# A change to a kernel

A Trainium2 kernel in raw Bass. Each change is traced through the code before it is run; then its result is given, and at the end why.

## The inputs

From the reference program:

~~~python
kernel_name = 'mk_vit_tower_cls_d1_tok_img768_r4_7d6f1a'
~~~

The reference program's inputs, by name, type and shape:

~~~text
x: float32 [16, 3, 96, 96]
cls_tok: float32 [1, 1, 192]
L0_tok_ln_gamma: float32 [3840]
L0_tok_ln_beta: float32 [3840]
L0_tok_W: float32 [3840, 192]
L0_tok_b: float32 [192]
L0_attn_w_q: float32 [192, 192]
L0_attn_b_q: float32 [192]
L0_attn_w_k: float32 [192, 192]
L0_attn_b_k: float32 [192]
L0_attn_w_v: float32 [192, 192]
L0_attn_b_v: float32 [192]
L0_attn_w_o: float32 [192, 192]
L0_attn_b_o: float32 [192]
L0_attn_bias_table: float32 [257, 12]
L0_ffn_router_w: float32 [192, 8]
L0_ffn_w_gate: float32 [8, 192, 192]
L0_ffn_w_up: float32 [8, 192, 192]
L0_ffn_w_down: float32 [8, 192, 192]
L0_ffn_ws_gate: float32 [192, 768]
L0_ffn_ws_up: float32 [192, 768]
L0_ffn_ws_down: float32 [768, 192]
L0_ffn_sg_w: float32 [192, 1]
L0_ffn_sg_b: float32 [1]
~~~

## The kernel

This version passes the check below. Parts that the changes do not touch are left out, as marked.

~~~python
from contextlib import ExitStack
import concourse.bass as bass
from concourse import mybir
F32 = mybir.dt.float32
F16 = mybir.dt.float16
ALU = mybir.AluOpType
ACT = mybir.ActivationFunctionType
AX = mybir.AxisListType
P = 128
IMAGES, POSITIONS, D = 16, 37, 192
N = IMAGES * POSITIONS
HALF = N // 2
TILES = 5
NPAD = TILES * P
REST = N - 4 * P
PATCH_DIM = 16 * 16 * 15
EPS = 1e-5
INNER, RING, RK = 6, 2, 96
CHUNKS = INNER + RING
SHIFTS = 5
HEADS, HD = 12, 16
GROUPS, LANES = 3, 4
BLOCK = GROUPS * POSITIONS
QROWS = 64 + POSITIONS
PAIRS = IMAGES // 2
VW = GROUPS * HD + GROUPS
QC, KC, VC, OC, RC = 0, 384, 768, 960, 1152
AW = RC + 9
CROWS = 97
EXPERTS, HID, SHARED = 8, 192, 768
FT = (SHARED + EXPERTS * HID) // P
ST = SHARED // P
PIECES = 3
PT_ = FT // PIECES
SX, SW, SPIX, SPW, SK, SQ, SP_, SV, SCTX, SH = 64.0, 64.0, 16.0, 256.0, 16.0, 4.0, 256.0, 16.0, 16.0, 16.0
XW = SX * SW
GATE_STEP = 6
CONSTS = 128 + 2 * CHUNKS + 1 + D + GROUPS + EXPERTS
# ... lines 39 to 43 left out
def kq_product(f):
    half, r = divmod(f, 6)
# ... lines 46 to 48 left out
def vit_kernel(nc, x_inner, x_ring, w_inner, w_ring, gb, consts, j_rev, ind, tok_b, cls, tab,
               aw_a, aw_b, aw_c, f_a, f_b, f_d, gate_rows, out):
    with ExitStack() as ctx:
        def sb(name, shape, dt=F32):
            return ctx.enter_context(nc.sbuf_tensor(name, shape, dt))
        def sem(name):
            return ctx.enter_context(nc.semaphore(name))
        PS = ctx.enter_context(nc.psum_tensor("PS", [P, 8, 512], F32))
        xs = sb("xs", [P, CHUNKS * N])
        xsv = xs[:, :].rearrange("p (c n) -> p c n", c=CHUNKS)
        slab = sb("slab", [P, SHIFTS * INNER * D])
        slabv = slab[:, :].rearrange("p (s c d) -> p s c d", s=SHIFTS, c=INNER)
        wring = sb("wring", [P, RING, D])
        xsq = sb("xsq", [P, 9 * N])
        xsqv = xsq[:, 0:CHUNKS * NPAD].rearrange("p (c n) -> p c n", c=CHUNKS)
        gbs = sb("gbs", [P, 2, SHIFTS * INNER + RING])
        cst = sb("cst", [P, CONSTS])
        ident = cst[:, 0:128]
        cnt = cst[:, 128:136]
        kscale = cst[:, 136:137]
        bmask = cst[:, 137:329]
        bones = cst[:, 329:332]
# ... lines 71 to 81 stand in the diff
        wef = sb("we", [P, CHUNKS * D])
        we = wef[:, :].rearrange("p (c d) -> p c d", c=CHUNKS)
        whl = sb("whl", [P, CHUNKS * (2 * D + 1) // 2])
        WHC = CHUNKS * (D + 1) // 2
        wh = whl[:, 0:WHC].bitcast(F16).rearrange("p (c d) -> p c d", c=CHUNKS)
        wl = whl[:, WHC:].bitcast(F16).rearrange("p (c d) -> p c d", c=CHUNKS)
        jrep = sb("jrep", [QROWS, 6, POSITIONS], F16)
        mkf = sb("mkf", [QROWS, QROWS])
        mksum = sb("mksum", [QROWS, POSITIONS])
        mk = sb("mk", [QROWS, QROWS], F16)
        csum = sb("csum", [P, D])
        small = sb("small", [P, 48, TILES])
        t1 = sb("t1", [P, TILES, D])
        h1 = sb("h1", [P, TILES, D])
        h2 = sb("h2", [P, TILES, D])
        hn = sb("hn", [P, TILES, 256])
# ... lines 98 to 103 left out
        awst = sb("awst", [P, 3, AW])
# ... lines 105 to 134 left out
        def split(p):
            r = (piece0, slab, xsq)[p]
            up = r[:, 0:3 * PC].bitcast(F16).rearrange("p (k g c) -> p k g c", k=3, g=2)
            dn = r[:, 3 * PC:3 * PC + PT_ * D].bitcast(F16).rearrange("p (k f d) -> p k f d", k=2, f=PT_)
            return up[:, 0], up[:, 1], up[:, 2], dn[:, 0], dn[:, 1]
        Gb = xs[:, 0:EXPERTS * N].rearrange("p (e n) -> p e n", e=EXPERTS)
        g8 = whl[:, 0:480].rearrange("p (k t e) -> p k t e", k=12, t=TILES)
        lg = whl[:, 480:525].rearrange("p (t e) -> p t e", t=TILES)
        Gf = whl[:, 525:565].rearrange("p (t e) -> p t e", t=TILES)
        GT = sb("GT", [EXPERTS, NPAD])
        work = vhl[:, 0:7 * HALF].rearrange("p (k n) -> p k n", k=7)
        silu, sgate, hf = work[:, 0:2], work[:, 2:4], work[:, 4:7]
        ABUF = 3
# ... lines 148 to 167 stand in the diff
        def xparts(cols, kc=CROWS):
            return [XAh[:, cols], XAh[:, cols], XB[:, cols], XAl[:, cols], XC[0:kc, cols]]
        def cparts(cols):
            return [CAh[:, cols], CAh[:, cols], CB[:, cols], CAl[:, cols], CC[:, cols]]
        def wparts(c0, c1):
            return [WAh[:, c0:c1], WAl[:, c0:c1], WB[:, c0:c1], WAh[:, c0:c1], WC[:, c0:c1]]
        def pair_cols(C, p, rows):
            c0 = 2 * p * POSITIONS
            return C[0:rows, c0:c0 + 2 * POSITIONS].rearrange("p (b q) -> p b q", b=2)
        def pair_queries(b, pr, k, rows):
            c0 = (2 * pr + k) * QROWS
            return PS[0:rows, b, c0:c0 + 2 * 64].rearrange("p (b q) -> p b q", b=2)[:, :, 0:POSITIONS]
        block = ctx.enter_context(nc.Block())
        @block.sync
        def _(sp):
# ... lines 183 to 208 stand in the diff
                    sp.wait_ge(S["v_fw"], 6)
                if p == 2:
                    sp.wait_ge(S["p_av"], PAIRS)
                cols = slice(p * PC, (p + 1) * PC)
                sa, sbb, sd = stages(p)
                sp.dma_start(sa, f_a[:, :, cols]).then_inc(d_f[p], 16)
                sp.dma_start(sbb, f_b[:, :, cols]).then_inc(d_f[p], 16)
                sp.dma_start(sd, f_d[:, p * PT_:(p + 1) * PT_, :]).then_inc(d_f[p], 16)
            sp.wait_ge(S["a_gt"], 2)
            sp.dma_start(gate_rows[:, :], GT[:, 0:N]).then_inc(d_gt, 16)
            sp.wait_ge(d_gt, 16)
            for e in range(EXPERTS):
                sp.dma_start(Gb[:, e, :], gate_rows[e:e + 1, :].to_broadcast([P, N])).then_inc(d_g[e], 16)
            for t0, t1_ in ((0, 2), (2, 4)):
                sp.wait_ge(S["v_fin"], t1_)
                sp.dma_start(out[t0 * P:t1_ * P, :].rearrange("(t p) d -> p t d", p=P),
                             fin[:, t0:t1_, 0:D]).then_inc(d_out, 16)
            sp.wait_ge(S["v_fin"], TILES)
            sp.dma_start(out[4 * P:N, :], fin[0:REST, 4, 0:D]).then_inc(d_out, 16)
            sp.wait_ge(d_out, 48)
# ... lines 229 to 281 stand in the diff
                   start=(t % 2 == 0), stop=True, skip_group_check=True).then_inc(S["p_bias"], 1)
            def transposes(n, banks, tiles):
                for t in tiles:
                    pe.wait_ge(S["v_hn"], TILES * n + t + 1)
                    oa = PS[:, banks[0], t * P:(t + 1) * P] if t < 3 else PS[:, banks[2], (t - 3) * P:(t - 2) * P]
                    ob = PS[:, banks[1], t * P:(t + 1) * P] if t < 3 else PS[:, banks[2], (t - 1) * P:t * P]
                    nc.tensor.transpose(oa, hn[:, t, 0:P], ident)
                    pe.wait_ge(S["a_dup"], TILES * n + t + 1)
                    nc.tensor.transpose(ob, hn[:, t, P:2 * P], ident).then_inc(S["p_t"], 1)
            transposes(0, (1, 2, 0), range(3))
            def tokens_ready(n, half, k):
                if k in (0, 2):
                    pe.wait_ge(S["a_hi"], 4 * n + 2 * half + (1 if k == 0 else 2))
                if k in (3, 4):
                    pe.wait_ge(S["v_lo"], 4 * n + 2 * half + (1 if k == 3 else 2))
            pe.wait_ge(S["a_aw"], 3)
            pe.wait_ge(S["v_awl"], 2)
            pe.wait_ge(S["g_awl"], 2)
            for f in range(12):
                q, g, half = kq_product(f)
# ... lines 302 to 308 left out
                for i, (w, x) in enumerate(zip(wparts(c0, c0 + P), xparts(cols))):
                    if f in (0, 6):
                        tokens_ready(0, half, i)
                    last = mm(PS[:, 3 + f % 4, 0:HALF], w, x, start=(i == 0), stop=(i == 4))
                last.then_inc(S["p_q" if q else "p_k"], 1)
            def values(i):
# ... lines 315 to 318 left out
                for b in (0, 1):
                    xr = [x[:, (2 * i + b) * BLOCK:(2 * i + b + 1) * BLOCK] for x in (RAh, RAh, RB, RAl, RC_)]
                    for k, (w, x) in enumerate(zip(wparts(VC, VC + D), xr)):
                        last = mm(PS[0:BLOCK, (7, 0, 1, 2)[i % 4], b * D:(b + 1) * D], x, w,
                                  start=(k == 0 and b == 0), stop=(k == 4), skip_group_check=True)
                last.then_inc(S["p_v"], 1)
            def scores(u):
# ... lines 326 to 330 left out
                for pair in range(2):
                    for bi in (0, 1):
                        b = 2 * (2 * u + pair) + bi
                        tok = slice(b * POSITIONS, (b + 1) * POSITIONS)
                        for g in range(GROUPS):
                            for Q in (Q1, Q2):
                                for r in range(LANES):
                                    rows = slice(32 * r, 32 * r + 32)
                                    col = pair * BLOCK + g * POSITIONS
                                    last = mm(PS[64 * bi:64 * bi + POSITIONS, 3 + r, col:col + POSITIONS],
                                              Q[rows, g, tok], KK[rows, g, tok], start=False, stop=(Q is Q2),
                                              skip_group_check=True)
                last.then_inc(S["p_s"], 1)
            def pt(p):
# ... lines 345 to 348 left out
                for r in range(LANES):
                    last = nc.tensor.transpose(PS[0:BLOCK, (7, 0)[p % 2], r * QROWS:(r + 1) * QROWS],
# ... lines 351 to 353 left out
            def av(p):
# ... lines 355 to 361 left out
                for bi in (0, 1):
                    q0, q1 = (0, 64) if bi == 0 else (64, QROWS)
                    for r in range(LANES):
                        c0 = (p % 2) * LANES * VW + r * VW
                        for k, (a, v) in enumerate(((PTh, vh), (PTl, vh), (PTh, vl))):
                            last = mm(PS[q0:q1, 1 if p < 6 else 6, c0:c0 + VW], a[:, p, r, q0:q1], v[:, 2 * p + bi, r, :],
                                      start=(p % 2 == 0 and r == 0 and k == 0), stop=(k == 2),
                                      skip_group_check=True)
# ... lines 370 to 382 left out
            def wo(t):
                need = min(2 * (t + 1), PAIRS)
                pe.wait_ge(S["v_clo"], need)
                tok = slice(t * P, (t + 1) * P)
                for k, (x, w) in enumerate(zip(cparts(tok), wparts(OC, OC + D))):
                    last = mm(PS[:, (3, 3, 4, 4, 5)[t], D * (t % 2):D * (t % 2) + D], x, w,
# ... lines 389 to 428 left out
            def router():
                pe.wait_ge(S["a_hi"], 8)
                pe.wait_ge(S["v_lo"], 8)
                for t in range(TILES):
                    tok = slice(t * P, (t + 1) * P)
                    for k, (x, w) in enumerate(zip(xparts(tok), wparts(RC, RC + 9))):
                        last = mm(PS[:, 7, 9 * t:9 * t + 9], x, w, start=(t == 0 and k == 0), stop=(k == 4),
                                  skip_group_check=True)
                last.then_inc(S["p_r"], 1)
            def gu(i):
                f, half = divmod(i, 2)
# ... lines 440 to 447 left out
                for m in range(2):
# ... lines 449 to 451 left out
                    for k, (w, x) in enumerate(zip(w5, xparts(cols, 64))):
                        if i < 2 and m == 0:
                            tokens_ready(1, i, k)
                        last = mm(PS[:, 3 + 2 * (i % 2) + m, 0:HALF], w, x, start=(k == 0), stop=(k == 4))
                last.then_inc(S["p_gu"], 1)
            def gates(k):
# ... lines 458 to 461 left out
                for t in (range(4) if k == 0 else (4,)):
                    last = nc.tensor.transpose(PS[0:EXPERTS, 7, t % 4 * P:(t % 4 + 1) * P], Gf[:, t, :], ident)
                last.then_inc(S["p_gt"], 1)
            def down(f):
# ... lines 466 to 474 left out
                for t in range(TILES):
                    tok = slice(t * P, (t + 1) * P)
                    o = PS[:, t // 2, D * (t % 2):D * (t % 2) + D]
                    for k, (a, w) in enumerate(((ah, Dh), (al, Dh), (ah, Dl))):
                        last = mm(o, a[:, f % ABUF, tok], w[:, f % PT_, :], start=(f in (0, ST) and t % 2 == 0 and k == 0),
# ... lines 480 to 483 left out
            for f in range(FT + 2):
                for half in range(2):
                    if f < FT:
                        gu(2 * f + half)
                    if 0 <= 2 * f + half - GATE_STEP < 2:
                        gates(2 * f + half - GATE_STEP)
# ... lines 490 to 492 left out
        def _(act):
            A = nc.scalar.activation
            def squares(i):
                act.wait_ge(d_x[i], 16)
                K = P if i < 3 else RK
                for j in (2 * i, 2 * i + 1):
                    A(xsqv[0:K, j, 0:N], xsv[0:K, j, :], ACT.Square,
                      scale=cntroot[0:K, j:j + 1]).then_inc(S["a_xsq"], 1)
            def pixels(i):
                act.wait_ge(d_x[i], 16)
# ... lines 503 to 539 stand in the diff
            def ffn_high(p, q):
                if q == 0:
                    act.wait_ge(d_f[p], 48)
                Ah, _, Bw, Dh, _ = split(p)
                k, m = divmod(q, 2)
# ... lines 545 to 552 stand in the diff
                A(small[:, row + 1, tiles[0]:tiles[-1] + 1], small[:, row, tiles[0]:tiles[-1] + 1],
                  ACT.Sqrt).then_inc(S["a_sqrt"], 1)
            def high_parts(n, banks, part):
                a, b = ((PS[:, banks[0], 0:FRONT], PS[:, banks[1], 0:FRONT]) if part == 0 else
                        (PS[:, banks[2], 0:2 * P], PS[:, banks[2], 2 * P:4 * P]))
                cols = slice(0, FRONT) if part == 0 else slice(FRONT, NPAD)
                act.wait_ge(S["p_t"], TILES * n + (3, 5)[part])
                if n == 1 and part == 0:
                    act.wait_ge(S["p_v"], PAIRS)
                A(XAh[:, cols], a, ACT.Copy, scale=SX).then_inc(S["a_hi"], 1)
                A(XB[:, cols], b, ACT.Copy, scale=SX).then_inc(S["a_hi"], 1)
            def copies(n, tiles):
                for t in tiles:
                    act.wait_ge(S["v_hn"], TILES * n + t + 1)
                    A(hn[:, t, D:256], hn[:, t, P:D], ACT.Copy).then_inc(S["a_dup"], 1)
            def kq_high(f):
                q, g, half = kq_product(f)
# ... lines 570 to 610 left out
            def ctx_high(i):
                act.wait_ge(S["p_ct"], 2 * i + 2)
                for k, C in enumerate((CAh, CB)):
                    for pr in (0, 1):
                        last = A(pair_cols(C, 2 * i + pr, P), pair_queries(2 if i < 3 else 7, pr, k, P), ACT.Copy)
                last.then_inc(S["a_chi"], 2)
            for u in range(4):
                for p in (2 * u, 2 * u + 1):
                    act.wait_ge(S["p_pt"], p + 1)
                    A(PTh[:, p].rearrange("p r q -> p (r q)"), PS[0:BLOCK, (7, 0)[p % 2], 0:LANES * QROWS], ACT.Copy,
                      scale=SP_).then_inc(S["a_pth"], 1)
# ... lines 622 to 645 left out
            def act_high(i):
                f, half = divmod(i, 2)
# ... lines 648 to 651 left out
            def gate_copy(k):
                act.wait_ge(S["p_gt"], k + 1)
                c0, c1 = ((0, 512), (512, NPAD))[k]
                A(GT[:, c0:c1], PS[0:EXPERTS, 7, 0:c1 - c0], ACT.Copy).then_inc(S["a_gt"], 1)
# ... lines 656 to 658 left out
                if i < 2 * FT:
                    silu_step(i)
                if i >= 1:
                    act_high(i - 1)
                if 2 <= i < 6:
                    ffn_high(1, i)
                if i in range(8, 20, 2):
                    ffn_high(2, (i - 8) // 2)
# ... lines 667 to 694 stand in the diff
            pool.wait_ge(S["g_awl"], 2)
            G.memset(vl[:, :, :, :].rearrange("p b r c -> p (b r c)"), 0.0).then_inc(S["g_pad"], 1)
            pool.wait_ge(S["g_pad"], 1)
            for i in range(PAIRS):
                pool.wait_ge(S["a_vh"], i + 2)
                G.tensor_tensor(vl[:, 2 * i:2 * i + 2, :, 0:GROUPS * HD],
                                vm[:, 2 * i:2 * i + 2, :].rearrange("p b (r c) -> p b r c", r=LANES),
                                vh[:, 2 * i:2 * i + 2, :, 0:GROUPS * HD], ALU.subtract).then_inc(S["g_vl"], 1)
            for p in range(PAIRS):
                pool.wait_ge(S["v_cn"], p + 1)
                G.tensor_copy(cn[:, p, D:256], cn[:, p, P:D]).then_inc(S["g_dup"], 1)
            def gated(i):
                f, half = divmod(i, 2)
# ... lines 708 to 713 left out
                G.tensor_tensor(sgate[:, i % 2, :], silu[:, i % 2, :], Gb[:, f_expert(f)[0], cols],
                                ALU.mult).then_inc(S["g_sg"], 1)
            def act_low(i):
                f, half = divmod(i, 2)
                cols = slice(half * HALF, (half + 1) * HALF)
                pool.wait_ge(S["a_ah"], i + 1)
                if half == 0 and f >= ABUF:
                    pool.wait_ge(S["p_dn"], f - ABUF + 1)
                G.tensor_tensor(al[:, f % ABUF, cols], hf[:, i % 3, :], ah[:, f % ABUF, cols],
                                ALU.subtract).then_inc(S["g_al"], 1)
            for i in range(2 * FT):
                if 2 * ST <= i < 2 * FT - 2 and not two_experts(i // 2):
                    gated(i)
                if i >= 1:
                    act_low(i - 1)
# ... lines 729 to 742 stand in the diff
                V.scalar_tensor_tensor(out=xl[0:K, 2 * i:2 * i + 2, 0:N], in0=xsv[0:K, 2 * i:2 * i + 2, :], scalar=SPIX,
                                       in1=xh[0:K, 2 * i:2 * i + 2, 0:N], op0=ALU.mult,
                                       op1=ALU.subtract).then_inc(S["v_xl"], 1)
            dve.wait_ge(d_gb, 16)
            def weights_low(i):
                K = P if i < 3 else RK
                dve.wait_ge(S["a_wh"], i + 1)
# ... lines 750 to 777 stand in the diff
            V.memset(CC[64:CROWS, :], SCTX)
            dve.wait_ge(d_tab, 64)
            dve.wait_ge(S["v_jm"], 1)
            two = (slice(0, POSITIONS), slice(64, QROWS))
            for r in two:
                V.tensor_reduce(mksum[r, :], tabs[r, :, :], AX.X, ALU.add).then_inc(S["v_jm"], 1)
                V.tensor_scalar(jrep[r, :, :], jrev[r, :].unsqueeze(1).to_broadcast([POSITIONS, 6, POSITIONS]),
                                16.0, None, ALU.mult).then_inc(S["v_jr"], 1)
            dve.wait_ge(S["v_jm"], 3)
            for r in two:
                for c0 in (0, 64):
                    V.tensor_scalar(mkf[r, c0:c0 + POSITIONS], mksum[r, :], 16.0 / HEADS, None,
                                    ALU.mult).then_inc(S["v_jm"], 1)
            dve.wait_ge(S["v_jm"], 7)
            for r in two:
                V.tensor_copy(mk[r, :], mkf[r, :]).then_inc(S["v_jm"], 1)
            dve.wait_ge(S["v_jm"], 9)
            V.tensor_tensor(mk[two[1], :], mkf[two[1], :], mk[two[1], :], ALU.subtract).then_inc(S["v_mk"], 1)
            def attention_low(k, c0, c1):
                W, hi, rows = ((WAl, WAh, slice(0, P)), (WB, WB, slice(64, P)))[k]
# ... lines 798 to 805 stand in the diff
                W, hi, st, r0 = (Al, Bw, Dl)[k], (Ah, Bw, Dh)[k], stages(p)[k], (0, 64, 0)[k]
                part = slice(3 * m, 3 * m + 3) if k == 2 else slice(m, m + 1)
                dve.wait_ge(S["a_fw"], 6 * p + q + 1)
                V.scalar_tensor_tensor(out=W[r0:P, part], in0=st[r0:P, part], scalar=SW, in1=hi[r0:P, part],
                                       op0=ALU.mult, op1=ALU.subtract).then_inc(S["v_fw"], 1)
            stat = [0]
            def step(instruction):
                instruction.then_inc(S["v_stat"], 1)
                stat[0] += 1
                dve.wait_ge(S["v_stat"], stat[0])
            def rsqrt(k, scale=1.0):
                row, tiles, ready = NORMS[k]
                v, sd, r, a, b, rs, o = (small[:, row + i, tiles[0]:tiles[-1] + 1] for i in (0, 1, 2, 3, 4, 5, 9))
                assert stat[0] == ready
                dve.wait_ge(S["a_sqrt"], k + 1)
                step(V.reciprocal(r, sd))
                V.tensor_scalar(rs, r, scale, None, ALU.mult)
                step(V.tensor_tensor(a, r, r, ALU.mult))
                step(V.scalar_tensor_tensor(out=b, in0=a, scalar=-0.5, in1=v, op0=ALU.mult, op1=ALU.mult))
                step(V.scalar_tensor_tensor(out=o, in0=b, scalar=1.5, in1=rs, op0=ALU.add, op1=ALU.mult))
# ... lines 826 to 838 stand in the diff
            for t in range(4):
# ... lines 840 to 846 stand in the diff
            centred(4)
            rsqrt(0, 1.0 / (SPIX * SPW))
            bn = [0]
            def residual(n, op, tiles):
                src = (h1, h2)[n]
                for t in tiles:
                    op(t).then_inc(S["v_h"], 1)
                for t in tiles:
                    dve.wait_ge(S["v_h"], TILES * (n + 1) + t + 1)
# ... lines 856 to 866 left out
            def normed(n, tiles):
                src, row = (h1, h2)[n], 10 * (n + 1)
                for t in tiles:
                    V.tensor_scalar(hn[:, t, 0:D], src[:, t, :], mv[:, t, 0:1], small[:, row + 9, t:t + 1],
                                    ALU.subtract, ALU.mult).then_inc(S["v_hn"], 1)
            def low_parts(n, banks, part):
                a, b = ((PS[:, banks[0], 0:FRONT], PS[0:64, banks[1], 0:FRONT]) if part == 0 else
                        (PS[:, banks[2], 0:2 * P], PS[0:64, banks[2], 2 * P:4 * P]))
                cols = slice(0, FRONT) if part == 0 else slice(FRONT, NPAD)
                for k, (dst, src, hi) in enumerate(((XAl[:, cols], a, XAh[:, cols]), (XC[0:64, cols], b, XB[0:64, cols]))):
                    dve.wait_ge(S["a_hi"], 4 * n + (k + 1 if part == 0 else 4))
                    V.scalar_tensor_tensor(out=dst, in0=src, scalar=SX, in1=hi, op0=ALU.mult,
                                           op1=ALU.subtract).then_inc(S["v_lo"], 1)
            dve.wait_ge(S["v_h"], TILES)
            def add_patches(t):
                dve.wait_ge(S["p_bias"], (2, 2, 4, 4, 5)[t])
                return V.scalar_tensor_tensor(
                    out=h1[:, t, :], in0=t1[:, t, :], scalar=small[:, 9, t:t + 1],
                    in1=PS[:, (6, 6, 7, 7, 0)[t], D * (t % 2):D * (t % 2) + D], op0=ALU.mult, op1=ALU.add)
            residual(0, add_patches, (0, 1, 2))
            variances(1)
# ... lines 888 to 893 stand in the diff
                cols = slice(half * HALF, (half + 1) * HALF)
                if q:
                    dve.wait_ge(S["a_q1"], GROUPS * half + g + 1)
                    V.scalar_tensor_tensor(out=Q2[:, g, cols], in0=PS[:, 3 + f % 4, 0:HALF], scalar=SQ / XW,
                                           in1=Q1[:, g, cols], op0=ALU.mult, op1=ALU.subtract).then_inc(S["v_q2"], 1)
                else:
                    dve.wait_ge(S["a_kh"], GROUPS * half + g + 1)
                    V.scalar_tensor_tensor(out=KK[:, g, cols], in0=PS[:, 3 + f % 4, 0:HALF], scalar=SK / XW,
                                           in1=kh[:, g, cols], op0=ALU.mult, op1=ALU.add).then_inc(S["v_kk"], 1)
            def thrice(i, half):
                R, X = ((RAh, XAh), (RAl, XAl), (RB, XB), (RC_, XC))[i]
                if i == 0:
                    dve.wait_ge(S["v_lo"], 2 + 2 * half)
                c0 = half * GROUPS * HALF
                V.tensor_copy(R[:, c0:c0 + GROUPS * HALF].rearrange("p (b g q) -> p b g q", b=PAIRS, g=GROUPS),
# ... lines 909 to 928 left out
                V.tensor_reduce(mx[:, u % 2], s, AX.X, ALU.max).then_inc(S["v_max"], 1)
# ... lines 930 to 958 left out
            def ctx_low(i):
                dve.wait_ge(S["a_chi"], 2 * i + 2)
                for k, (C, hi, rows) in enumerate(((CAl, CAh, P), (CC, CB, 64))):
                    for pr in (0, 1):
                        p = 2 * i + pr
                        last = V.tensor_tensor(pair_cols(C, p, rows), pair_queries(2 if i < 3 else 7, pr, k, rows),
# ... lines 965 to 1052 left out
            def product(i):
                dve.wait_ge(S["a_silu"], i + 1)
                src = silu
                f, half = divmod(i, 2)
                if two_experts(f) or f == FT - 1:
# ... lines 1058 to 1061 left out
                    for r0, r1, e in ((0, 64, e0), (64, P, e1)) if e0 != e1 else ((0, P, e0),):
                        last = V.tensor_tensor(sgate[r0:r1, i % 2, :], silu[r0:r1, i % 2, :],
# ... lines 1064 to 1123 left out
def _layouts(x, cls_tok, L0_tok_ln_gamma, L0_tok_ln_beta, L0_tok_W, L0_tok_b, L0_attn_w_q, L0_attn_b_q, L0_attn_w_k,
# ... lines 1125 to 1133 left out
    for py in range(6):
# ... lines 1135 to 1149 left out
    consts = np.concatenate([
# ... lines 1151 to 1160 left out
    aw_c = np.zeros((CROWS, AW), f32)
# ... lines 1162 to 1168 left out
    first = (np.arange(NPAD) % POSITIONS == 0) & (np.arange(NPAD) < N)
# ... lines 1170 to 1196 left out
~~~

## The check

Each version is built for the chip and then run in the instruction-level simulator with its race detector on. The run must end, and the outputs must be finite and agree with the reference within bounds. A version can fail by a data race, a semaphore race, a deadlock, NaN or inf, wrong values, a read of memory that it has not written, or a refusal by the build. The simulator fills memory that was never written with NaN and refuses most reads of bytes that still belong to an earlier tile.

## Change 1, to the kernel above

~~~diff
--- before.py
+++ after.py
@@ -71,11 +71,12 @@
         cst_rank = cst[:, 332:340]
         cntroot = cst[:, 340:348]
         jrev = sb("jrev", [QROWS, POSITIONS])
-        inds = sb("inds", [2, NPAD])
-        tokb = sb("tokb", [1, D])
-        biasrow = sb("biasrow", [2, D])
+        inds = sb("inds", [P, NPAD])
+        tokb = sb("tokb", [P, D])
+        biasrow = sb("biasrow", [P, D])
         tabs = sb("tabs", [QROWS, POSITIONS, HEADS])
         one = sb("one", [P, 1])
+        oneh = sb("oneh", [P, 1], F16)
         xhl = sb("xhl", [P, CHUNKS * NPAD])
         xhlv = xhl[:, :].bitcast(F16).rearrange("p (k c n) -> p k c n", k=2, c=CHUNKS)
         xh, xl = xhlv[:, 0], xhlv[:, 1]
@@ -148,20 +149,21 @@
         ahlv = kq[:, 0:ABUF * NPAD].bitcast(F16).rearrange("p (k b n) -> p k b n", k=2, b=ABUF)
         ah, al = ahlv[:, 0], ahlv[:, 1]
         acc = t1
-        wsum = hn[:, 0:3, :].rearrange("p t d -> p (t d)")[:, 0:3 * D]
+        sqrows = hn[:, 0:3, :].rearrange("p t d -> p (t d)")[:, 0:NPAD]
+        gbflat = gbs[:, :, :].rearrange("p k c -> p (k c)")
         fin = hn
         d_x = [sem(f"d_x{i}") for i in range(4)]
-        d_w = [sem(f"d_w{i}") for i in range(SHIFTS + 1)]
+        d_w = [sem(f"d_w{i}") for i in range(4)]
         d_gb, d_cst, d_rows, d_tab, d_aw = sem("d_gb"), sem("d_cst"), sem("d_rows"), sem("d_tab"), sem("d_aw")
         d_f = [sem(f"d_f{i}") for i in range(PIECES)]
         d_g = [sem(f"d_g{e}") for e in range(EXPERTS)]
         d_gt, d_out = sem("d_gt"), sem("d_out")
-        names = """p_st p_cs p_bw p_main p_bias p_t p_k p_q p_v p_s p_pt p_av p_ct p_wo p_r p_gt p_gu p_dn p_end
-                   a_first a_xh a_xsq a_ring a_bw a_cs a_aw a_wh a_sqrt a_hi a_kh a_q1 a_vh a_exp a_pth a_chi a_e a_dup a_sig a_gt
+        names = """p_sq p_st p_bw p_main p_bias p_t p_k p_q p_v p_s p_pt p_av p_ct p_wo p_r p_gt p_gu p_dn p_end
+                   a_first a_xh a_xsq a_s0 a_ring a_bw a_sqr a_cs a_aw a_wh a_sqrt a_hi a_kh a_q1 a_vh a_exp a_pth a_chi a_e a_dup a_sig a_gt
                    a_fw a_silu a_ah
-                   v_one v_pad v_jm v_jr v_xl v_fold v_wl v_awl v_mk v_stat v_h v_hn v_lo  v_kk v_q2 v_vm v_xr v_sg v_max v_sub
+                   v_one v_ind v_pad v_aw0 v_jm v_jr v_xl v_fold v_wl v_awl v_mk v_stat v_h v_hn v_lo  v_kk v_q2 v_vm v_xr v_sg v_max v_sub
                    v_ptl v_cn v_rd v_clo v_lg v_gate v_gx v_fw v_hf v_acc v_fin v_al v_bn
-                   g_sum g_cs g_awl g_pad g_vl g_sg g_al g_dup""".split()
+                   g_awl g_pad g_vl g_sg g_al g_dup""".split()
         S = {n: sem(n) for n in names}
         def bank(b, rows=P):
             return PS[0:rows, b, :]
@@ -183,26 +185,22 @@
             def load_pixels(i):
                 rows, src = (P, x_inner[:, 2 * i:2 * i + 2, :]) if i < 3 else (RK, x_ring)
                 sp.dma_start(xsv[0:rows, 2 * i:2 * i + 2, :], src).then_inc(d_x[i], 16)
+            def load_weights(i):
+                if i < 3:
+                    sp.dma_start(slabv[:, :, 2 * i:2 * i + 2, :],
+                                 w_inner[:, :, 2 * i:2 * i + 2, :].rearrange("s p c d -> p s c d")).then_inc(d_w[i], 16)
+                else:
+                    sp.dma_start(wring[0:RK, :, :], w_ring).then_inc(d_w[i], 16)
             sp.dma_start(gbs[:, :, :], gb).then_inc(d_gb, 16)
-            for s in range(SHIFTS):
-                sp.dma_start(slabv[:, s], w_inner[s]).then_inc(d_w[s], 16)
-                if s == 0:
-                    sp.dma_start(cst[:, :], consts).then_inc(d_cst, 16)
-                    load_pixels(0)
-                if s == 1:
-                    sp.dma_start(wring[0:RK, :, :], w_ring).then_inc(d_w[SHIFTS], 16)
-                    load_pixels(1)
-            load_pixels(2)
-            load_pixels(3)
-            sp.dma_start(tokb[:, :], tok_b).then_inc(d_rows, 16)
-            sp.dma_start(biasrow[1:2, :], cls).then_inc(d_rows, 16)
-            sp.dma_start(inds[:, :], ind).then_inc(d_rows, 16)
-            for r0 in (0, 64):
-                sp.dma_start(tabs[r0:r0 + POSITIONS, :, :], tab).then_inc(d_tab, 16)
-                sp.dma_start(jrev[r0:r0 + POSITIONS, :], j_rev).then_inc(d_tab, 16)
+            for i in range(4):
+                load_weights(i)
+                load_pixels(i)
+            sp.wait_ge(S["v_aw0"], 1)
             sp.dma_start(awst[:, 0, :], aw_a).then_inc(d_aw, 16)
             sp.dma_start(awst[:, 1, :], aw_b).then_inc(d_aw, 16)
-            sp.dma_start(awst[0:CROWS, 2, :], aw_c).then_inc(d_aw, 16)
+            sp.dma_start(awst[0:64, 2, :], aw_c[0:64, :]).then_inc(d_aw, 16)
+            for r0 in (64, 96):
+                sp.dma_start(awst[r0:r0 + 1, 2, :], aw_c[r0:r0 + 1, :]).then_inc(d_aw, 16)
             for p in range(PIECES):
                 if p == 1:
                     sp.wait_ge(S["a_fw"], 6)
@@ -229,53 +227,64 @@
         @block.tensor
         def _(pe):
             mm = nc.tensor.matmul
-            def beta_rows(first, chunks, weights):
-                for j, (K, w) in enumerate(zip(chunks, weights)):
-                    mm(PS[0:1, 2, 0:D], gbs[0:K, 1, first + j:first + j + 1], w, start=(first + j == 0), stop=False)
-            pe.wait_ge(d_gb, 16)
-            for s in range(SHIFTS):
-                pe.wait_ge(d_w[s], 16)
-                beta_rows(s * INNER, [P] * INNER, [slabv[:, s, j, :] for j in range(INNER)])
-                if s == 1:
-                    pe.wait_ge(d_w[SHIFTS], 16)
-                    beta_rows(SHIFTS * INNER, [RK] * RING, [wring[0:RK, j, :] for j in range(RING)])
-            def square_sums():
-                pe.wait_ge(S["g_sum"], 3)
-                pe.wait_ge(S["v_pad"], 1)
-                for t in range(TILES):
-                    for k in (0, 1):
-                        last = mm(PS[:, 1, t:t + 1], xsqv[:, k, t * P:(t + 1) * P], one[:, :],
-                                  start=(t == 0 and k == 0), stop=(k == 1), skip_group_check=True)
-                last.then_inc(S["p_st"], 1)
-            def weight_sums():
-                pe.wait_ge(S["g_cs"], 4)
-                pe.wait_ge(S["a_bw"], 1)
-                mm(PS[:, 2, 0:D], one[:, :].to_broadcast([P, P]), wsum[:, 0:D], start=True,
-                   stop=True).then_inc(S["p_cs"], 1)
-            pe.wait_ge(S["a_cs"], 1)
-            for j in range(CHUNKS):
-                if j == 2:
-                    pe.wait_ge(d_rows, 48)
+            def beta_rows(i):
+                if i == 0:
+                    pe.wait_ge(d_gb, 16)
+                pe.wait_ge(d_w[i], 16)
+                if i < 3:
+                    parts = [(s * INNER + j, P, slabv[:, s, j, :]) for s in range(SHIFTS) for j in (2 * i, 2 * i + 1)]
+                else:
+                    parts = [(SHIFTS * INNER + j, RK, wring[0:RK, j, :]) for j in range(RING)]
+                for n, (j, K, w) in enumerate(parts, 10 * i):
+                    q = 32 * (n % 4)
+                    last = mm(PS[q:q + 32, 2, 0:D], gbflat[0:K, j + 1:j + 33], w, start=(n < 4), stop=(n >= 28))
+                if i == 3:
+                    last.then_inc(S["p_bw"], 1)
+            def square_rows(i):
+                if i == 0:
                     pe.wait_ge(S["v_one"], 1)
-                    mm(PS[0:1, 2, 0:D], one[0:1, :], tokb[:, :], start=False, stop=True).then_inc(S["p_bw"], 1)
-                if j == INNER + 1:
-                    weight_sums()
-                K = P if j < INNER else RK
-                pe.wait_ge(S["a_xh"], j // 2 + 1)
-                pe.wait_ge(S["v_xl"], j // 2 + 1)
-                pe.wait_ge(S["a_wh"], j // 2 + 1)
-                pe.wait_ge(S["v_wl"], j // 2 + 1)
-                for t in range(TILES):
-                    tok = slice(t * P, (t + 1) * P)
-                    o = PS[:, 3 + t // 2, 200 * (t % 2):200 * (t % 2) + D + 1]
-                    mm(o, xh[0:K, j, tok], wh[0:K, j, :], start=(j == 0 and t % 2 == 0), stop=False,
-                       skip_group_check=True)
-                    mm(o, xl[0:K, j, tok], wh[0:K, j, :], start=False, stop=False, skip_group_check=True)
-                    last = mm(o[:, 0:D], xh[0:K, j, tok], wl[0:K, j, :], start=False, stop=(j == CHUNKS - 1),
-                              skip_group_check=True)
-            last.then_inc(S["p_main"], 1)
-            square_sums()
-            pe.wait_ge(S["a_bw"], 1)
+                pe.wait_ge(S["a_xsq"], 2 * i + 2)
+                K = P if i < 3 else RK
+                for half in (0, 1):
+                    for j in (2 * i, 2 * i + 1):
+                        q = 32 * (j % 4)
+                        last = mm(PS[q:q + 32, 6 + half, 0:HALF], one[0:K, :].to_broadcast([K, 32]),
+                                  xsqv[0:K, j, half * HALF:(half + 1) * HALF], start=(j < 4), stop=(j >= 4))
+                if i == 3:
+                    last.then_inc(S["p_sq"], 1)
+            def patches(i):
+                if i == 0:
+                    pe.wait_ge(S["a_cs"], 1)
+                K = P if i < 3 else RK
+                pe.wait_ge(S["a_xh"], i + 1)
+                pe.wait_ge(S["v_xl"], i + 1)
+                pe.wait_ge(S["a_wh"], i + 1)
+                pe.wait_ge(S["v_wl"], i + 1)
+                for j in (2 * i, 2 * i + 1):
+                    for n, w in enumerate((wh, wl)):
+                        mm(PS[:, 1, 64:64 + D], oneh[0:K, :].to_broadcast([K, P]), w[0:K, j, 0:D],
+                           start=(j == 0 and n == 0), stop=(j == CHUNKS - 1 and n == 1), skip_group_check=True)
+                    for t in range(TILES):
+                        tok = slice(t * P, (t + 1) * P)
+                        o = PS[:, 3 + t // 2, 256 * (t % 2):256 * (t % 2) + D + 1]
+                        mm(o, xh[0:K, j, tok], wh[0:K, j, :], start=(j == 0 and t % 2 == 0), stop=False,
+                           skip_group_check=True)
+                        mm(o, xl[0:K, j, tok], wh[0:K, j, :], start=False, stop=False, skip_group_check=True)
+                        last = mm(o[:, 0:D], xh[0:K, j, tok], wl[0:K, j, :], start=False, stop=(j == CHUNKS - 1),
+                                  skip_group_check=True)
+                if i == 3:
+                    last.then_inc(S["p_main"], 1)
+            for i in range(4):
+                beta_rows(i)
+                square_rows(i)
+                patches(i)
+            pe.wait_ge(S["a_sqr"], 1)
+            for t in range(TILES):
+                last = mm(PS[:, 1, t:t + 1], sqrows[:, t * P:(t + 1) * P], one[:, :], start=False, stop=True,
+                          skip_group_check=True)
+            last.then_inc(S["p_st"], 1)
+            pe.wait_ge(S["a_bw"], 3)
+            pe.wait_ge(d_rows, 80)
             for t in range(TILES):
                 tok = slice(t * P, (t + 1) * P)
                 mm(PS[:, (6, 6, 7, 7, 0)[t], D * (t % 2):D * (t % 2) + D], inds[:, tok], biasrow[:, :],
@@ -503,37 +512,66 @@
                 K = P if i < 3 else RK
                 A(xh[0:K, 2 * i:2 * i + 2, 0:N], xsv[0:K, 2 * i:2 * i + 2, :], ACT.Copy,
                   scale=SPIX).then_inc(S["a_xh"], 1)
+            nc.scalar.dma_start(cst[:, :], consts).then_inc(d_cst, 16)
+            nc.scalar.dma_start(tokb[0:1, :], tok_b).then_inc(d_rows, 16)
+            nc.scalar.dma_start(tokb[32:33, :], cls).then_inc(d_rows, 16)
+            act.wait_ge(S["v_ind"], 1)
+            nc.scalar.dma_start(inds[31:P:32, :], ind[0:1, :].to_broadcast([4, NPAD])).then_inc(d_rows, 16)
+            nc.scalar.dma_start(inds[0:1, :], ind[0:1, :]).then_inc(d_rows, 16)
+            nc.scalar.dma_start(inds[32:33, :], ind[1:2, :]).then_inc(d_rows, 16)
+            for r0 in (0, 64):
+                nc.scalar.dma_start(tabs[r0:r0 + 36, :, :], tab[0:36]).then_inc(d_tab, 16)
+                nc.scalar.dma_start(tabs[r0 + 36:r0 + 37, :, :], tab[36:37]).then_inc(d_tab, 16)
+                nc.scalar.dma_start(jrev[r0:r0 + 36, :], j_rev[0:36, :]).then_inc(d_tab, 16)
+                nc.scalar.dma_start(jrev[r0 + 36:r0 + 37, :], j_rev[36:37, :]).then_inc(d_tab, 16)
             act.wait_ge(S["v_one"], 1)
             A(small[:, 47, 0:1], one[:, :], ACT.Square).then_inc(S["a_first"], 1)
             act.wait_ge(d_cst, 16)
-            pixels(0)
-            squares(0)
-            pixels(1)
-            squares(1)
             A(wh[:, :, D:D + 1].rearrange("p c o -> p (c o)"), cnt, ACT.Copy).then_inc(S["a_cs"], 1)
-            act.wait_ge(d_w[SHIFTS], 16)
             act.wait_ge(d_gb, 16)
-            for j in range(RING):
-                A(we[0:RK, INNER + j, :], wring[0:RK, j, :], ACT.Identity,
-                  scale=gbs[0:RK, 0, 30 + j:31 + j]).then_inc(S["a_ring"], 1)
+            def first_shift(i):
+                act.wait_ge(d_w[i], 16)
+                if i < 3:
+                    for j in (2 * i, 2 * i + 1):
+                        A(we[:, j, :], slabv[:, 0, j, :], ACT.Identity, scale=gbs[:, 0, j:j + 1]).then_inc(S["a_s0"], 1)
+                else:
+                    for j in range(RING):
+                        A(we[0:RK, INNER + j, :], wring[0:RK, j, :], ACT.Identity,
+                          scale=gbs[0:RK, 0, 30 + j:31 + j]).then_inc(S["a_ring"], 1)
             def weights_high(i):
                 K = P if i < 3 else RK
                 if i < 3:
-                    act.wait_ge(S["v_fold"], (SHIFTS - 1) * INNER + 2 * i + 2)
+                    act.wait_ge(S["v_fold"], 2 * (SHIFTS - 1) * (i + 1))
                 else:
                     act.wait_ge(S["a_ring"], RING)
                 A(wh[0:K, 2 * i:2 * i + 2, 0:D], we[0:K, 2 * i:2 * i + 2, :], ACT.Copy, scale=SPW).then_inc(S["a_wh"], 1)
+            first_shift(0)
+            pixels(0)
+            squares(0)
             weights_high(0)
+            first_shift(1)
+            pixels(1)
+            squares(1)
+            weights_high(1)
+            first_shift(2)
             pixels(2)
-            weights_high(1)
             squares(2)
+            first_shift(3)
+            pixels(3)
             weights_high(2)
-            pixels(3)
+            weights_high(3)
             squares(3)
-            weights_high(3)
             act.wait_ge(S["p_bw"], 1)
-            A(biasrow[0:1, :], PS[0:1, 2, 0:D], ACT.Copy).then_inc(S["a_bw"], 1)
-            act.wait_ge(d_aw, 48)
+            A(biasrow[:, :], PS[:, 2, 0:D], ACT.Copy).then_inc(S["a_bw"], 1)
+            act.wait_ge(d_rows, 80)
+            act.wait_ge(S["a_bw"], 1)
+            A(biasrow[0:1, :], tokb[0:1, :], ACT.Copy).then_inc(S["a_bw"], 1)
+            A(biasrow[32:33, :], tokb[32:33, :], ACT.Copy).then_inc(S["a_bw"], 1)
+            act.wait_ge(S["p_sq"], 1)
+            A(sqrows[:, 0:N].rearrange("p (a n) -> p a n", a=2), PS[:, 6:8, 0:HALF], ACT.Copy).then_inc(S["a_sqr"], 1)
+            act.wait_ge(S["p_main"], 1)
+            A(csum[:, :], PS[:, 1, 64:64 + D], ACT.Copy).then_inc(S["a_cs"], 1)
+            act.wait_ge(d_aw, 80)
             A(WAh[:, :], awst[:, 0, :], ACT.Copy, scale=SW).then_inc(S["a_aw"], 1)
             A(WB[:, :], awst[:, 1, :], ACT.Copy, scale=SW).then_inc(S["a_aw"], 1)
             A(WC[:, :], awst[0:CROWS, 2, :], ACT.Copy, scale=SW).then_inc(S["a_aw"], 1)
@@ -545,8 +583,6 @@
                 W, st = (Ah, Bw, Dh)[k], stages(p)[k]
                 part = slice(3 * m, 3 * m + 3) if k == 2 else slice(m, m + 1)
                 A(W[:, part], st[:, part], ACT.Copy, scale=SW).then_inc(S["a_fw"], 1)
-            act.wait_ge(S["p_cs"], 1)
-            A(csum[:, :], PS[:, 2, 0:D], ACT.Copy, scale=SPW).then_inc(S["a_cs"], 1)
             def root(k):
                 row, tiles, ready = NORMS[k]
                 act.wait_ge(S["v_stat"], ready)
@@ -667,28 +703,7 @@
         @block.gpsimd
         def _(pool):
             G = nc.gpsimd
-            def square_sum(i):
-                K = P if i < 3 else RK
-                pool.wait_ge(S["a_xsq"], 2 * i + 2)
-                if i > 1:
-                    pool.wait_ge(S["g_sum"], i - 1)
-                G.tensor_tensor(xsqv[0:K, 0:2, 0:N], xsqv[0:K, 0:2, 0:N], xsqv[0:K, 2 * i:2 * i + 2, 0:N],
-                                ALU.add).then_inc(S["g_sum"], 1)
-            square_sum(1)
-            pool.wait_ge(S["v_fold"], SHIFTS * INNER)
-            G.tensor_tensor(wsum[:, :], wef[:, 0:3 * D], wef[:, 3 * D:6 * D], ALU.add).then_inc(S["g_cs"], 1)
-            pool.wait_ge(S["a_ring"], RING)
-            pool.wait_ge(S["g_cs"], 1)
-            G.tensor_tensor(wsum[0:RK, 0:2 * D], wsum[0:RK, 0:2 * D], wef[0:RK, 6 * D:8 * D],
-                            ALU.add).then_inc(S["g_cs"], 1)
-            for k in (1, 2):
-                pool.wait_ge(S["g_cs"], k + 1)
-                G.tensor_tensor(wsum[:, 0:D], wsum[:, 0:D], wsum[:, k * D:(k + 1) * D], ALU.add).then_inc(S["g_cs"], 1)
-            pool.wait_ge(S["g_cs"], 4)
-            square_sum(2)
-            square_sum(3)
             pool.wait_ge(S["a_aw"], 3)
-            pool.wait_ge(S["g_sum"], 3)
             G.tensor_scalar(awst[96:97, 2, :], awst[96:97, 2, :], SW, None, ALU.mult).then_inc(S["g_awl"], 1)
             pool.wait_ge(S["g_awl"], 1)
             G.tensor_tensor(WC[96:97, :], awst[96:97, 2, :], WC[96:97, :], ALU.subtract).then_inc(S["g_awl"], 1)
@@ -729,14 +744,17 @@
         @block.vector
         def _(dve):
             V = nc.vector
-            V.memset(one[:, :], 1.0).then_inc(S["v_one"], 1)
+            V.memset(inds[:, :], 0.0).then_inc(S["v_ind"], 1)
+            V.memset(one[:, :], 1.0)
+            V.memset(oneh[:, :], 1.0).then_inc(S["v_one"], 1)
+            V.memset(awst[64:CROWS, 2, :], 0.0).then_inc(S["v_aw0"], 1)
             V.memset(xh[:, :, N:NPAD], 0.0)
             V.memset(xl[:, :, N:NPAD], 0.0)
             V.memset(XC[64:CROWS, :], SX)
             V.memset(mk[:, :], 0.0)
             V.memset(jrep[:, :, :], 0.0)
             V.memset(mkf[:, :], 0.0).then_inc(S["v_jm"], 1)
-            V.memset(xsqv[:, 0:2, N:NPAD], 0.0).then_inc(S["v_pad"], 1)
+            V.memset(sqrows[:, N:NPAD], 0.0).then_inc(S["v_pad"], 1)
             def pixels_low(i):
                 K = P if i < 3 else RK
                 dve.wait_ge(S["a_xh"], i + 1)
@@ -750,28 +768,24 @@
                 V.scalar_tensor_tensor(out=wl[0:K, 2 * i:2 * i + 2, :], in0=we[0:K, 2 * i:2 * i + 2, :], scalar=SPW,
                                        in1=wh[0:K, 2 * i:2 * i + 2, 0:D], op0=ALU.mult,
                                        op1=ALU.subtract).then_inc(S["v_wl"], 1)
-            for s in range(SHIFTS):
-                dve.wait_ge(d_w[s], 16)
-                for j in range(INNER):
-                    gamma = gbs[:, 0, s * INNER + j:s * INNER + j + 1]
-                    if s == 0:
-                        V.tensor_scalar(we[:, j, :], slabv[:, s, j, :], gamma, None, ALU.mult).then_inc(S["v_fold"], 1)
-                    else:
-                        dve.wait_ge(S["v_fold"], (s - 1) * INNER + j + 1)
-                        V.scalar_tensor_tensor(out=we[:, j, :], in0=slabv[:, s, j, :], scalar=gamma, in1=we[:, j, :],
+            def fold(i):
+                dve.wait_ge(d_w[i], 16)
+                for s in range(1, SHIFTS):
+                    for j in (2 * i, 2 * i + 1):
+                        if s == 1:
+                            dve.wait_ge(S["a_s0"], j + 1)
+                        else:
+                            dve.wait_ge(S["v_fold"], 2 * (SHIFTS - 1) * i + 2 * (s - 2) + j % 2 + 1)
+                        V.scalar_tensor_tensor(out=we[:, j, :], in0=slabv[:, s, j, :],
+                                               scalar=gbs[:, 0, s * INNER + j:s * INNER + j + 1], in1=we[:, j, :],
                                                op0=ALU.mult, op1=ALU.add).then_inc(S["v_fold"], 1)
-                    if s == SHIFTS - 1 and j == 3:
-                        weights_low(0)
-                if s == 0:
-                    pixels_low(0)
-            pixels_low(1)
-            weights_low(1)
-            pixels_low(2)
-            weights_low(2)
+            for i in range(3):
+                fold(i)
+                pixels_low(i)
+                weights_low(i)
             pixels_low(3)
             weights_low(3)
             dve.wait_ge(S["v_wl"], 4)
-            dve.wait_ge(S["g_cs"], 2)
             for C in (CAh, CAl, CB):
                 V.memset(C[:, N:NPAD], 0.0)
             V.memset(CC[0:64, N:NPAD], 0.0)
@@ -798,8 +812,6 @@
                 dve.wait_ge(S["a_aw"], k + 1)
                 V.scalar_tensor_tensor(out=W[rows, c0:c1], in0=awst[rows, k, c0:c1], scalar=SW, in1=hi[rows, c0:c1],
                                        op0=ALU.mult, op1=ALU.subtract).then_inc(S["v_awl"], 1)
-            attention_low(0, 0, VC)
-            attention_low(1, 0, VC)
             def ffn_low(p, q):
                 Ah, Al, Bw, Dh, Dl = split(p)
                 k, m = divmod(q, 2)
@@ -826,13 +838,11 @@
             nmean, nsq = small[:, 6, :], small[:, 7, :]
             def centred(t):
                 V.scalar_tensor_tensor(out=t1[:, t, :], in0=csum[:, :], scalar=small[:, 6, t:t + 1],
-                                       in1=PS[:, 3 + t // 2, 200 * (t % 2):200 * (t % 2) + D], op0=ALU.mult,
+                                       in1=PS[:, 3 + t // 2, 256 * (t % 2):256 * (t % 2) + D], op0=ALU.mult,
                                        op1=ALU.add).then_inc(S["v_h"], 1)
             dve.wait_ge(S["p_main"], 1)
-            V.tensor_scalar(small[:, 6, 0:4].rearrange("p (a b) -> p a b", a=2),
-                            PS[:, 3:5, 0:400].rearrange("p a (b c) -> p a b c", b=2)[:, :, :, D], -1.0 / PATCH_DIM,
-                            None, ALU.mult)
-            step(V.tensor_scalar(small[:, 6, 4:5], PS[:, 5, D:D + 1], -1.0 / PATCH_DIM, None, ALU.mult))
+            step(V.tensor_scalar(nmean, PS[:, 3:6, :].rearrange("p a (b c) -> p (a b) c", b=2)[:, 0:TILES, D],
+                                 -1.0 / PATCH_DIM, None, ALU.mult))
             V.tensor_tensor(nsq, nmean, nmean, ALU.mult).then_inc(S["v_stat"], 1)
             stat[0] += 1
             dve.wait_ge(S["a_cs"], 2)
@@ -840,7 +850,8 @@
                 centred(t)
             dve.wait_ge(S["v_stat"], stat[0])
             dve.wait_ge(S["p_st"], 1)
-            step(V.tensor_scalar(small[:, 8, :], PS[:, 1, 0:TILES], 1.0 / PATCH_DIM, None, ALU.mult))
+            step(V.tensor_scalar(small[:, 8, :], PS[:, 1, 0:TILES], 1.0 / (32 * PATCH_DIM), None,
+                                 ALU.mult))
             step(V.scalar_tensor_tensor(out=small[:, 3, :], in0=nsq, scalar=-1.0 / SPIX ** 2, in1=small[:, 8, :],
                                         op0=ALU.mult, op1=ALU.add))
             step(V.tensor_scalar(small[:, 0, :], small[:, 3, :], 0.0, EPS, ALU.max, ALU.add))
@@ -888,6 +899,8 @@
             residual(0, add_patches, (3, 4))
             rsqrt(1)
             normed(0, range(3))
+            attention_low(0, 0, VC)
+            attention_low(1, 0, VC)
             variances(2)
             def kq_low(f):
                 q, g, half = kq_product(f)
~~~

### Trace

1. The hunks, in order.
   - Buffers: `inds`, `tokb`, `biasrow` grow to 128 partitions, and `oneh` (fp16) is new.
   - Names: `wsum` becomes `sqrows` over `hn`, `gbflat` views `gbs`, `d_w` has 4 entries, and the semaphore names change.
   - SP queue: weights load per chunk pair; the constant, row and table loads leave; `aw_c` becomes three DMAs behind `v_aw0`.
   - PE: beta rows go to four quadrants of bank 2, squares to banks 6 and 7, weight column sums to bank 1 columns 64:256, and main products step by 256.
   - ACT: it issues the moved DMAs, takes shift 0 of the fold, and copies biasrow, `sqrows` and `csum`.
   - Pool: the square and weight sums leave.
   - DVE: new memsets, `fold` per chunk pair, moved `attention_low`, a single mean read, and a divisor of 32·PATCH_DIM.

2. Beta rows. `gbflat[0:K, j+1:j+33]` is 32 columns whose last is column j+32, which is beta j. For j=0 that is 1:33 and for j=31 it is 32:64, inside the 64 columns. Output row q+31 therefore holds the wanted sum. `enumerate(parts, 10 * i)` gives n = 0..9, 10..19, 20..29, 30..31. Each quadrant starts once (n<4) and stops once (n>=28). The Trainium skill's PSUM page makes the zero region bank × quadrant, so the four starts do not clear each other.

3. Bias rows. `inds` is zeroed (`v_ind`), and ACT waits for that before its DMAs. Rows 31, 63, 95, 127 and 0 take `ind[0]`; row 32 takes `ind[1]`. `biasrow` gets all 128 rows of bank 2, then rows 0 and 32 are replaced after `act.wait_ge(S["a_bw"], 1)`. Five row DMAs give 80, and both waiters ask for 80. PE waits for `a_bw` 3, the full count. This closes.

4. Squares. For i=0, chunks 0 and 1 start quadrants 0 and 1; for i=1, chunks 2 and 3 start quadrants 2 and 3; for i=2 and 3, chunks 4..7 accumulate with stop. Every row of a quadrant holds the same sum, so summing 128 rows gives 32 times the total, which matches `1.0 / (32 * PATCH_DIM)`. `sqrows` is 640 of 768 columns: 0:592 come from ACT, and 592:640 from the memset that increments `v_pad`. No printed line now waits on `v_pad`. PE does wait for `v_xl`, whose instructions follow that memset on VectorE's strict FIFO queue, the same kind of order that the untouched `xh` pad memset depends on. The next writer of these bytes, `normed(0)`, comes after DVE's `p_st` wait.

5. Fold. `first_shift` raises `a_s0` to 2, 4, 6. `fold(0)` raises `v_fold` to 8, `fold(1)` to 16 and `fold(2)` to 24. `weights_high(i)` waits for 8(i+1). Inside `fold(1)`, s=2, j=2 waits for 9, the increment of s=1, j=2; s=4, j=3 waits for 14, that of s=3, j=3. ACT's wait for 8 needs only `a_s0` and `d_w` on DVE's side, so there is no cycle. `weights_low` waits for `a_wh`, and `pixels_low` for `a_xh`, both issued by ACT ahead of anything that needs them.

6. Weight column sums. The `oneh` products over `wh` and `wl` give the sum scaled by SPW, so the new `csum` copy needs no scale. The start at j=0, n=0 clears all of bank 1. The later `start=False` products on columns 0:5 find clear bits and overwrite, so the values are right.

7. Bank 1 order. After `p_main`, PE has `pe.wait_ge(S["a_sqr"], 1)` and then writes `PS[:, 1, t:t + 1]`. ACT does the `sqrows` copy (`a_sqr`), then `act.wait_ge(S["p_main"], 1)`, then reads `PS[:, 1, 64:64 + D]`. Does anything put that read before PE's writes? `a_sqr` precedes the read on ACT, and PE does not wait for the second `a_cs` before those writes. So a TensorE write and a ScalarE read of bank 1, same quadrants, are unordered. The PSUM page says that this collides even at disjoint columns. This is a real fault of the bank-conflict kind.

8. Attention weights. Memset of rows 64:97 first (`v_aw0`), then five DMAs: 2 + 1 + 2, count 80; ACT waits for 80. Rows 65..95 remain zero. `attention_low` runs later, but still raises `v_awl` to 2 for PE, and `a_aw` comes from ACT without needing that DVE work. No cycle appears.

9. Table loads. The old SP loop issued two DMAs for each of two `r0`, total 64. The new ACT loop issues four for each `r0`:
   `tabs[r0:r0 + 36]`, `tabs[r0 + 36:r0 + 37]`, `jrev[r0:r0 + 36]`, `jrev[r0 + 36:r0 + 37]`, each `.then_inc(d_tab, 16)`.
   The total is 8 · 16 = 128. The consumer lies outside every hunk and is printed: `dve.wait_ge(d_tab, 64)`, followed by `V.tensor_reduce(mksum[r, :], tabs[r, :, :], ...)` and the `jrev` read for both `r` in `two`. Does 64 name the r0=0 four? The DMA page says that DMAs on one queue are not ordered in completion, and that a shared semaphore's count can be filled by a later DMA's engines. So any mix of the eight can meet 64.

10. Can another wait cover the missing 64? DVE's preceding waits are on `d_gb`, `d_w`, `a_xh`, `a_s0`, `v_fold`, `a_wh`, `v_wl` and `v_jm`. ACT's DMA issue precedes its `a_xh` work, but issue is not completion. ACT waits for `d_cst` and `d_rows`, neither of which counts the table DMAs. Nothing printed waits for 128. The four r0=64 transfers in particular have no guaranteed completion before the reads of rows 64..100. In a usual timing all eight have landed by then, so the values may well be right; the wait itself is still ambiguous.

11. Mean read. `PS[:, 3:6, :]` split by 256 merges to six groups of stride 256; the first five at column 192 match the new offsets `256 * (t % 2)`. `centred` uses the same offsets. Two groups need 256 + 193 = 449 columns, inside a bank.

12. Ranking. DVE reaches the `d_tab` wait after `v_wl` 4 and a few memsets. PE needs `v_wl` 4 before the last patches, which must end before `p_main`. So the ambiguous wait at step 9 is met before the bank 1 collision at step 7. It holds on every schedule, since 64 of 128 names no particular DMAs. The forecast is a semaphore race on `d_tab`; the unordered `tabs` read or the bank 1 conflict, both data races, are the alternative.

Verdict before the run: it fails with a semaphore race (chance of passing: 3 in 100).

### Result

The version failed with a semaphore race.

~~~text
SemaphoreRace: DVE (I-2728) waits for semaphore $111 d_tab >= 64, which can be met by Activation (I-2041) (incremented it to 16), Activation (I-2042) (incremented it to 32), Activation (I-2043) (incremented it to 48), Activation (I-2044) (incremented it to 64) and also by Activation (I-2045) (incremented it to 80), Activation (I-2046) (incremented it to 96), Activation (I-2047) (incremented it to 112), Activation (I-2048) (incremented it to 128): on hardware the wait may pass after either.
~~~

## Trying a fix

Step 9 found it: DVE (I-2728) still asks `d_tab` >= 64, while Activation's I-2041 to I-2048 raise it to 128, so the repair asks for all eight. The other moved DMA counts match. Step 7's unordered bank 1 accesses need PE to wait for the second `a_cs`.

~~~diff
--- before.py
+++ after.py
@@ -280,4 +280,5 @@
                 patches(i)
             pe.wait_ge(S["a_sqr"], 1)
+            pe.wait_ge(S["a_cs"], 2)
             for t in range(TILES):
                 last = mm(PS[:, 1, t:t + 1], sqrows[:, t * P:(t + 1) * P], one[:, :], start=False, stop=True,
@@ -791,5 +792,5 @@
             V.memset(CC[0:64, N:NPAD], 0.0)
             V.memset(CC[64:CROWS, :], SCTX)
-            dve.wait_ge(d_tab, 64)
+            dve.wait_ge(d_tab, 128)
             dve.wait_ge(S["v_jm"], 1)
             two = (slice(0, POSITIONS), slice(64, QROWS))
~~~

At 128 every table and `jrev` transfer has landed, and no mix of fewer completions meets the wait. ACT issues all eight after `v_ind`, so no cycle arises. The `a_cs` wait puts the `csum` read before PE's columns 0:5 of bank 1; ACT reaches that copy after `p_sq` and `p_main`, both already issued by PE. The remaining risk is an overlay of buffers in left-out lines, such as those behind the moved `attention_low`. A pass is likely. Chance of passing: 82 in 100.

The patched version passed the check.

The run confirms that the patched counts and order pass; it was not repeated on a chip. The `d_tab` wait is a cure. The `a_cs` wait orders the two bank 1 accesses of step 7, but no run tested it alone. The overlap that it takes away, of the `csum` copy with PE's square sums, is the collision itself. Putting that copy ahead of the `sqrows` copy on ACT, so that `a_sqr` covers both, is another place, which was not run.

## Why change 1 failed

The deciding rule is on the Trainium skill's DMA page: completion is not FIFO per issuing engine, and a shared count short of the full total does not say which bytes have landed. Before the change, SP issued two table DMAs per trip, so the awaited count was the full one. A chip could read `tabs` or `jrev` rows too early, because no other printed wait counts these DMAs; actual damage on a chip was not run.

The trace in hindsight. The forecast was right. Steps 9 and 10 decided it.

Step 10's list of "preceding waits" holds for the reads; `dve.wait_ge(S["v_jm"], 1)` stands before them but after the `d_tab` wait. Step 5 is false in "needs only `a_s0` and `d_w`": DVE also passes `dve.wait_ge(d_gb, 16)` before `fold`, and `fold` waits on `v_fold`. This does not alter the finding of no cycle. Step 12's "is met before the bank 1 collision" does not follow: DVE's `d_tab` wait and PE's last patches both come after `v_wl` 4, but no printed wait orders one before the other, so only the run shows which fault is reported.

Step 10's "usual timing" remark is a guess, not run. The first run settles that the semaphore race is reported first. No run shows the bank 1 conflict of step 7, which the code supports: the patched version closes it together with the count, so whether the check would have reported it stays open.

To carry over. When a change splits or moves DMAs that share one semaphore, recount every increment and compare the total with each wait on that semaphore, including waits outside the diff. A wait for less than the total is safe only where each increment that it does not count is ordered after the wait, or after the increments that it counts.
